# A change to a kernel

A Trainium2 kernel in raw Bass. Each change is traced through the code before it is run; then its result is given, and at the end why.

## The inputs

From the reference program:

~~~python
kernel_name = 'mk_adj_ffn_d1_adj_r2_300630'
_drawn_inputs = setup_inputs
def setup_inputs(seed: int=0):
    np.random.seed(seed)
    _w = jnp.asarray
    def _rec_inputs():
        import jax
        import jax.numpy as jnp
        _gk = jax.random.key(seed)
        x = -0.0002928 + 1 * jax.random.normal(jax.random.fold_in(_gk, 1), (64, 128, 128), jnp.float32)
        _a = jax.random.bernoulli(jax.random.fold_in(_gk, 2), 0.0625, (64, 128, 128))
        adj = _a.astype(jnp.int32)
        return (x, adj)
    x, adj = _rec_inputs()
    def _L0_gnn_setup():
        import jax, jax.numpy as jnp
        import numpy as np
        NEG_INF = -9000000000000000.0
        ALPHA = 0.2
        key = jax.random.key(seed)
        k1, k2, k3, k4 = jax.random.split(key, 4)
        B, N, Fin, Fout = (8, 1024, 128, 128)
        h = jax.random.normal(k1, (B, N, Fin), dtype=jnp.float32)
        adj = jax.random.randint(k2, (B, N, N), 0, 2, dtype=jnp.int32)
        W = jax.random.normal(k3, (Fin, Fout), dtype=jnp.float32) * 0.05
        a = jax.random.normal(k4, (2 * Fout, 1), dtype=jnp.float32) * 0.05
        return {'h': h, 'adj': adj, 'W': W, 'a': a}
    _L0_gnn_all = _L0_gnn_setup()
    _L0_gnn_in = {k: v for k, v in _L0_gnn_all.items() if k in ('W', 'a')}
    del _L0_gnn_all
    def _L0_ffn_setup():
        import jax, jax.numpy as jnp
        import numpy as np
        B, T, D, H, E = (16, 2048, 128, 256, 8)
        key = jax.random.key(seed)
        ks = jax.random.split(key, 5)
        x = jax.random.normal(ks[0], (B, T, D), dtype=jnp.float32)
        gate_w = jax.random.normal(ks[1], (D, E), dtype=jnp.float32) * 0.02
        gate_b = jnp.zeros((E,), dtype=jnp.float32)
        W1 = jax.random.normal(ks[2], (E, D, H), dtype=jnp.float32) * 0.02
        b1 = jnp.zeros((E, H), dtype=jnp.float32)
        W2 = jax.random.normal(ks[3], (E, H, D), dtype=jnp.float32) * 0.02
        b2 = jnp.zeros((E, D), dtype=jnp.float32)
        return {'x': x, 'gate_w': gate_w, 'gate_b': gate_b, 'W1': W1, 'b1': b1, 'W2': W2, 'b2': b2}
    _L0_ffn_all = _L0_ffn_setup()
    _L0_ffn_in = {k: v for k, v in _L0_ffn_all.items() if k in ('gate_w', 'gate_b', 'W1', 'b1', 'W2', 'b2')}
    del _L0_ffn_all
    return {'x': x, 'adj': adj, 'L0_gnn_W': _L0_gnn_in['W'], 'L0_gnn_a': _L0_gnn_in['a'], 'L0_ffn_gate_w': _L0_ffn_in['gate_w'], 'L0_ffn_gate_b': _L0_ffn_in['gate_b'], 'L0_ffn_W1': _L0_ffn_in['W1'], 'L0_ffn_b1': _L0_ffn_in['b1'], 'L0_ffn_W2': _L0_ffn_in['W2'], 'L0_ffn_b2': _L0_ffn_in['b2']}
def setup_inputs(seed=0):
    import zlib
    import numpy as np
    out = dict(_drawn_inputs(seed))
    spreads = {'L0_ffn_gate_b': (0.0, 0.49), 'L0_ffn_b1': (0.0, 0.8), 'L0_ffn_b2': (0.0, 0.365)}
    factors = {'L0_ffn_gate_w': 2.783, 'L0_ffn_W1': 6.515, 'L0_ffn_W2': 5.918}
    for name, (base, spread) in spreads.items():
        noise = np.random.default_rng([zlib.crc32(name.encode()), seed]).standard_normal(out[name].shape)
        drawn = base * np.exp(spread * noise) if base else spread * noise
        out[name] = jnp.asarray(drawn.astype(out[name].dtype))
    for name, factor in factors.items():
        out[name] = (out[name] * factor).astype(out[name].dtype)
    return out
~~~

## The kernel

This version passes the check below. Parts that the changes do not touch are left out, as marked.

~~~python
from contextlib import ExitStack
import concourse.bass as bass
from concourse import mybir
F32 = mybir.dt.float32
F32R = mybir.dt.float32r
BF16 = mybir.dt.bfloat16
I32 = mybir.dt.int32
ALU = mybir.AluOpType
ACT = mybir.ActivationFunctionType
AX_X = mybir.AxisListType.X
P = 128
GB = 8
E = 8
HC = 2
NC = E * (E - 1) // 2
REGION = 65 * P
NT = 64 + NC - 1
WE = P + 8 + 2 + 8
WK = P + 8 + 2
ROW = 133
SHIFT, RSTD, CWA, CWB, TOK = 128, 129, 130, 131, 132
B1 = HC * P
W2C = B1 + HC
B2C = W2C + HC * P
WCOLS = B2C + P
XR = 8
WR = 3
NO_TOKEN = 1 << 20
HALF_MASK = -(2.0 ** 52)
SLOPE = 0.2
XB = 5
WB = 3
BOUNDED = "the table holds numbers of experts, 0 to 7"
EPS = 1e-5
def build(nc, x, adj, W, a, gate_w, gate_b, W1, b1, W2, b2, out, sorted_rows):
    NG = x.shape[0] // GB
    N_GRAPHS = x.shape[0]
# ... lines 38 to 40 left out
    with ExitStack() as ctx:
        def sb(name, shape, dt=F32):
            return ctx.enter_context(nc.sbuf_tensor(name, shape, dt))
        def sem(name):
            return ctx.enter_context(nc.semaphore(name))
        wh_ps = ctx.enter_context(nc.psum_tensor("wh_ps", [P, 3, 512], F32))
        at_ps = ctx.enter_context(nc.psum_tensor("at_ps", [P, 3, 512], F32))
        q_ps = ctx.enter_context(nc.psum_tensor("q_ps", [P, 1024], F32))
# ... lines 49 to 52 left out
        earlier = sb("earlier", [P, P], BF16)
# ... lines 54 to 65 left out
        minus_half = sb("minus_half", [P, 2 * GB])
# ... lines 67 to 75 left out
        b2_raw = sb("b2_raw", [65, E, P])
        b2_part = sb("b2_part", [65, E, P], BF16)
        b2_rest = sb("b2_rest", [65, E, P])
        experts = sb("experts", [P, E, WCOLS])
# ... lines 80 to 83 left out
        bn = sb("bn", [P, 2 * GB, 6])
        stat = sb("stat", [P, 6, 2 * GB])
        minus_mean = sb("minus_mean", [P, GB, 2])
        rstd = sb("rstd", [P, 2, 2 * GB])
        bn_start = sb("bn_start", [P, 4, GB, 6])
        stat_start = sb("stat_start", [P, 5, GB])
        rstd_start = sb("rstd_start", [P, 4, GB])
        xT = sb("xT", [P, GB, P])
        wh = sb("wh", [P, WB, GB, WK + 1])
# ... lines 93 to 125 left out
        consts = sem("consts")
# ... lines 127 to 131 left out
        b2_loaded = sem("b2_loaded")
        centre_ready = sem("centre_ready")
        filled = sem("filled")
        setup_pe = sem("setup_pe")
        setup_act = sem("setup_act")
        b2_step = sem("b2_step")
        start_step = sem("start_step")
        ln_step = sem("ln_step")
        rstd_start_ready = sem("rstd_start_ready")
        rstd_ready = sem("rstd_ready")
        mask_ready = sem("mask_ready")
        xT_done = sem("xT_done")
        xT_ready = sem("xT_ready")
        wh_done = sem("wh_done")
        wh_ready = sem("wh_ready")
# ... lines 147 to 150 left out
        scores_copied = sem("scores_copied")
# ... lines 152 to 155 left out
        probsT_ready = sem("probsT_ready")
# ... lines 157 to 164 left out
        place_step = sem("place_step")
        rows_sorted = sem("rows_sorted")
# ... lines 167 to 179 left out
        o_stored = [sem(f"o_stored{k}") for k in range(XR)]
        LS = 4
        LN = 4
        RT = 20
        PL = 3
        OS = 2
        def bank(ps, g):
            return ps[:, g // 3, :], g % 3
        block = ctx.enter_context(nc.Block())
        @block.sync
        def _(sp):
            def load_x(g):
                if g >= XB:
                    sp.wait_ge(x1_ready, g - XB + 1)
                sp.dma_start(xin[:, g % XB, :, :], x_v[g]).then_inc(x_loaded[g % XB], 16)
            def load_adj(g):
                if g >= 2:
                    sp.wait_ge(mask_ready, g - 1)
                sp.dma_start(adj_sb[:, g % 2, :].rearrange("n (g m) -> n g m", g=GB), adj_v[g])\
                    .then_inc(adj_loaded[g % 2], 16)
# ... lines 200 to 207 left out
            load_adj(1)
            load_x(2)
            sp.dma_start(gb_row[:, :], gate_b.rearrange("(o e) -> o e", o=1).broadcast_to([P, E])).then_inc(gb_loaded, 16)
            sp.dma_start(experts[:, :, 0:B1], W1.rearrange("e d h -> d e h")).then_inc(experts_loaded, 16)
            w2_v = W2.rearrange("e (c p) d -> c p e d", c=HC)
            for c in range(HC):
                sp.dma_start(experts[:, :, W2C + c * P:W2C + (c + 1) * P], w2_v[c]).then_inc(experts_loaded, 16)
            b2_v = b2.rearrange("(o e) d -> o e d", o=1)
            sp.wait_ge(filled, 2)
            for k in range(3):
                sp.dma_start(b2_raw[32 * k:32 * k + 1, :, :], b2_v).then_inc(b2_loaded, 16)
            load_x(3)
            load_x(4)
            for g in range(2, NG):
                load_adj(g)
                if g + 3 < NG:
                    load_x(g + 3)
            sp.dma_start(sorted_rows.rearrange("(c r) w -> r c w", r=REGION)[0:P],
                         no_row[:, None, :].broadcast_to([P, NC, ROW])).then_inc(no_rows_stored, 16)
            sp.wait_ge(no_rows_stored, 16)
            sp.wait_ge(rows_sorted, 16 * N_GRAPHS)
            sp.wait_ge(table_ready, 1)
# ... lines 230 to 237 left out
        def _(pool):
            def rstd_of_start(g):
                pool.wait_ge(start_step, LS * g + LS)
                nc.gpsimd.tensor_tensor(rstd_start[:, g, :], stat_start[:, 4, :], minus_half[:, 0:GB], ALU.pow)\
                    .then_inc(rstd_start_ready, 1)
# ... lines 243 to 255 left out
            nc.gpsimd.affine_select(out=selector[:, :, :], in_=selector_raw[:, :, :], compare_op=ALU.not_equal,
                                    fill=1.0, base=-2 * GB, pattern=[[-1, 2 * GB], [0, P]], channel_multiplier=1)\
                .then_inc(consts, 2)
            nc.gpsimd.memset(wh[:, :, :, WK:WK + 1], 1.0)
            nc.gpsimd.memset(chosen[:, GB, :], 0.0)
            nc.gpsimd.affine_select(out=earlier[:, :], in_=ones_bf[:, 0:P], compare_op=ALU.is_gt, fill=0.0, base=0,
                                    pattern=[[1, P]], channel_multiplier=-1)
# ... lines 263 to 278 left out
            def sort_rows(first, last):
                for t in range(first, last):
                    nc.gpsimd.indirect_dma_start(
                        out=sorted_rows, out_offset=bass.IndirectOffsetOnAxis(ap=pos[:, t:t + 1], axis=0),
                        in_=rows[:, t, :], in_offset=None).then_inc(rows_sorted, 16)
            def rstd_of(i):
                w = GB if i + 4 >= NG else 2 * GB
                pool.wait_ge(ln_step, LN * i + LN)
                if i >= 2:
                    pool.wait_ge(wh_ready, min(i + 3, NG))
                nc.gpsimd.tensor_tensor(rstd[:, i % 2, 0:w], stat[:, 5, 0:w], minus_half[:, 0:w], ALU.pow)\
                    .then_inc(rstd_ready, 1)
            for g in range(1, 4):
                rstd_of_start(g)
            for i in range(NG):
                if i >= 2:
                    pool.wait_ge(place_step, PL * (i - 1))
                    sort_rows((i - 2) * GB, (i - 2) * GB + 4)
                rstd_of(i)
                if i >= 2:
                    sort_rows((i - 2) * GB + 4, (i - 1) * GB)
            for i in range(NG - 2, NG):
                pool.wait_ge(place_step, PL * (i + 1))
                sort_rows(i * GB, (i + 1) * GB)
            for n in range(NT):
                pool.wait_ge(o_step, OS * n + OS)
                nc.gpsimd.indirect_dma_start(
                    out=out_v, out_offset=bass.IndirectOffsetOnAxis(ap=xt[:, n % XR, TOK:TOK + 1].bitcast(I32), axis=0),
# ... lines 307 to 309 left out
        def _(act):
            def make_mask(g):
                act.wait_ge(adj_loaded[g % 2], 16 * (g // 2) + 16)
                if g >= 2:
                    act.wait_ge(scores_done, 2 * (g - 1))
                nc.scalar.activation(mask[:, g % 2, :], adj_sb[:, g % 2, :], ACT.Sign, bias=half_col[:, :], scale=-1.0)\
                    .then_inc(mask_ready, 1)
            def copy_xT(g, h):
                act.wait_ge(xT_done, 2 * g + h + 1)
                if g >= 1:
                    act.wait_ge(wh_done, g)
                nc.scalar.activation(xT[:, 4 * h:4 * h + 4, :].rearrange("d g n -> d (g n)"), q_ps[:, h * 512:(h + 1) * 512],
                                     ACT.Copy).then_inc(xT_ready, 1)
            def copy_wh(g):
                act.wait_ge(wh_done, g + 1)
                if g < 4:
                    act.wait_ge(rstd_start_ready, g + 1)
                    by = rstd_start[:, g, :]
                else:
                    act.wait_ge(rstd_ready, g - 3)
                    by = rstd[:, g % 2, GB:2 * GB]
                if g >= WB:
                    act.wait_ge(attn_done, 3 * (g - WB + 1))
                if g == 0:
                    act.wait_ge(consts, 14)
                for k in range(GB):
                    src, o = bank(wh_ps, k)
                    nc.scalar.activation(wh[:, g % WB, k, 0:WK], src[:, o * WE:o * WE + WK], ACT.Copy, scale=by[:, k:k + 1])
                nc.scalar.activation(x_gate[:, g * GB:g * GB + 6, :].rearrange("n (b k) e -> n b k e", b=2),
                                     wh_ps[:, 0:2, 0:3 * WE].rearrange("n b (k c) -> n b k c", k=3)[:, :, :, WK:WE], ACT.Copy)
                nc.scalar.activation(x_gate[:, g * GB + 6:g * GB + 8, :],
                                     wh_ps[:, 2, 0:2 * WE].rearrange("n (k c) -> n k c", k=2)[:, :, WK:WE], ACT.Copy)\
                    .then_inc(wh_ready, 1)
            def copy_s(g):
                act.wait_ge(s_done, g + 1)
                if g >= 1:
                    act.wait_ge(scores_done, 2 * g)
                nc.scalar.activation(s_rows[:, :], q_ps[0:32, 0:P], ACT.Copy).then_inc(s_ready, 1)
            def copy_scores(g, h):
                act.wait_ge(scores_done, 2 * g + h + 1)
                if g >= 1:
                    act.wait_ge(lrelu_ready, 2 * (g - 1) + h + 1)
                nc.scalar.activation(scores[:, h * 512:(h + 1) * 512], q_ps[:, h * 512:(h + 1) * 512], ACT.Copy)\
                    .then_inc(scores_copied, 1)
# ... lines 354 to 363 left out
            def copy_probsT(g, h):
                act.wait_ge(probsT_done, 2 * g + h + 1)
                if g >= 1 and h == 0:
                    act.wait_ge(attn_done, 3 * g)
                nc.scalar.activation(probsT[:, 4 * h:4 * h + 4, :].rearrange("m g n -> m (g n)"),
                                     q_ps[:, h * 512:(h + 1) * 512], ACT.Copy).then_inc(probsT_ready, 1)
            def exp_router(g):
                act.wait_ge(router_step, RT * g + 5)
                nc.scalar.activation(r_exp[:, :, :], logits[:, g * GB:(g + 1) * GB, :], ACT.Exp).then_inc(router_exp, 1)
            def copy_rank(g):
                act.wait_ge(rank_done, g + 1)
                if g >= 2:
                    act.wait_ge(place_step, PL * (g - 1))
                nc.scalar.activation(rank[:, g % 2, :, :].rearrange("n g c -> n (g c)"), q_ps[:, 0:(GB + 1) * NC], ACT.Copy)\
                    .then_inc(rank_ready, 1)
            act.wait_ge(setup_pe, 2)
            nc.scalar.activation(w_ext[:, 0:P], wh_ps[:, 0, 0:P], ACT.Copy)
            nc.scalar.activation(wT[:, :], wh_ps[:, 0, P:2 * P], ACT.Copy)
            nc.scalar.activation(w_ext[:, WK:WE], wh_ps[:, 0, 2 * P:2 * P + E], ACT.Copy)
# ... lines 383 to 389 left out
            copy_xT(0, 1)
            make_mask(0)
            copy_wh(0)
            copy_s(0)
            copy_scores(0, 0)
            copy_scores(0, 1)
            copy_xT(1, 0)
            copy_xT(1, 1)
            make_mask(1)
            for i in range(NG):
                if 1 <= i and i + 1 < NG:
                    copy_s(i + 1)
                exp(i)
                if 1 <= i and i + 1 < NG:
                    copy_scores(i + 1, 0)
                    copy_scores(i + 1, 1)
                copy_probsT(i, 0)
                copy_probsT(i, 1)
                if i == 0:
                    copy_wh(1)
                    copy_s(1)
                    copy_scores(1, 0)
                    copy_scores(1, 1)
                    copy_xT(2, 0)
                    copy_xT(2, 1)
                if i + 2 < NG:
                    copy_wh(i + 2)
                if i >= 2:
                    copy_rank(i - 2)
                if i >= 1:
                    exp_router(i - 1)
                if i + 3 < NG:
                    copy_xT(i + 3, 0)
                    copy_xT(i + 3, 1)
                if i + 2 < NG:
                    make_mask(i + 2)
            copy_rank(NG - 2)
            exp_router(NG - 1)
            copy_rank(NG - 1)
            act.wait_ge(table_done, 1)
            nc.scalar.activation(tile_rows[0:1, :, :].rearrange("o k n -> o (k n)"), wh_ps[0:1, 2, 0:3 * P], ACT.Copy)\
                .then_inc(table_ready, 1)
# ... lines 432 to 447 left out
            def normalise(n):
                act.wait_ge(xt_loaded[n % XR], 16 * (n // XR) + 16)
                if n >= 2:
                    act.wait_ge(xnT_done, n - 1)
                t = xt[:, n % XR, :]
                nc.scalar.activation(xn[:, n % 2, :], t[:, 0:P], ACT.Identity, bias=t[:, SHIFT:SHIFT + 1],
                                     scale=t[:, RSTD:RSTD + 1]).then_inc(xn_ready, 1)
            normalise(0)
            normalise(1)
            copy_xnT(0)
            normalise(2)
# ... lines 459 to 465 left out
        def _(dve):
            def stats_at_start(g):
                dve.wait_ge(x_loaded[g], 16)
                for k in range(GB):
                    last = nc.vector.bn_stats(bn_start[:, g, k, :], xin[:, g, k, :])
                last.then_inc(start_step, 1)
                if g >= 1:
                    dve.wait_ge(rstd_start_ready, g)
                dve.wait_ge(start_step, LS * g + 1)
                nc.vector.tensor_tensor(stat_start[:, 0, :], bn_start[:, g, :, 1], bn_start[:, g, :, 4], ALU.subtract)
                nc.vector.tensor_tensor(stat_start[:, 1, :], bn_start[:, g, :, 2], bn_start[:, g, :, 5], ALU.add)\
                    .then_inc(start_step, 1)
                dve.wait_ge(start_step, LS * g + 2)
                nc.vector.scalar_tensor_tensor(out=stat_start[:, 2, :], in0=stat_start[:, 0, :], scalar=0.25,
                                               in1=stat_start[:, 0, :], op0=ALU.mult, op1=ALU.mult)
                nc.vector.tensor_scalar(stat_start[:, 3, :], stat_start[:, 1, :], 1.0 / P, EPS, ALU.mult, ALU.add)\
                    .then_inc(start_step, 1)
                dve.wait_ge(start_step, LS * g + 3)
                nc.vector.tensor_tensor(stat_start[:, 4, :], stat_start[:, 2, :], stat_start[:, 3, :], ALU.add)\
                    .then_inc(start_step, 1)
            def split_s(g):
                dve.wait_ge(wh_ready, g + 1)
                if g >= 1:
                    dve.wait_ge(s_done, g)
                cols = wh[:, g % WB, :, P + E:P + E + 2].rearrange("n g w -> n w g")
                nc.vector.tensor_copy(s_cols[:, 0, :, :], cols).then_inc(split_step, 1)
                dve.wait_ge(split_step, 2 * g + 1)
                nc.vector.tensor_tensor(s_cols[:, 1, :, :], cols, s_cols[:, 0, :, :].bitcast(F32), ALU.subtract)\
                    .then_inc(split_step, 1)
# ... lines 495 to 501 left out
            def row_max(g, h):
                dve.wait_ge(lrelu_ready, 2 * g + h + 1)
                nc.vector.tensor_reduce(less_max[:, 4 * h:4 * h + 4],
                                        lrelu[:, h * 512:(h + 1) * 512].rearrange("n (g m) -> n g m", g=4), AX_X, ALU.max,
                                        negate=True).then_inc(max_ready, 1)
            def softmax_shift(g):
                leaky(g, 0)
                leaky(g, 1)
                row_max(g, 0)
                row_max(g, 1)
            def row_sums(g, b):
                n = 3 if b < 2 else 2
                dve.wait_ge(attn_done, 3 * g + b + 1)
                nc.vector.reciprocal(rowinv[:, 3 * b:3 * b + n],
                                     at_ps[:, b, 0:n * (WK + 1)].rearrange("n (k c) -> n k c", k=n)[:, :, WK])\
                    .then_inc(rowinv_ready, 1)
            def x1(g, k):
                if k % 3 == 0:
                    dve.wait_ge(rowinv_ready, 3 * g + k // 3 + 1)
                src, o = bank(at_ps, k)
                last = nc.vector.scalar_tensor_tensor(
                    out=rows[:, g * GB + k, 0:P], in0=src[:, o * (WK + 1):o * (WK + 1) + P],
                    scalar=rowinv[:, k:k + 1], in1=xin[:, g % XB, k, :], op0=ALU.mult, op1=ALU.add)
                if k == GB - 1:
                    last.then_inc(x1_ready, 1)
# ... lines 527 to 535 left out
            def of_x1(i, k):
                if k == 0:
                    dve.wait_ge(x1_ready, i + 1)
                last = nc.vector.bn_stats(bn[:, k, :], rows[:, i * GB + k, 0:P])
                if k == GB - 1 and i + 4 >= NG:
                    last.then_inc(ln_step, 1)
            def of_x(i, k):
# ... lines 543 to 546 left out
                if k == GB - 1:
                    last.then_inc(ln_step, 1)
            def norms(i):
                w = GB if i + 4 >= NG else 2 * GB
                if i >= 1:
                    dve.wait_ge(rstd_ready, i)
                dve.wait_ge(ln_step, LN * i + 1)
                nc.vector.tensor_tensor(stat[:, 0, 0:w], bn[:, 0:w, 1], bn[:, 0:w, 4], ALU.subtract)
                nc.vector.tensor_tensor(stat[:, 1, 0:GB], bn[:, 0:GB, 1], bn[:, 0:GB, 4], ALU.add)
                nc.vector.tensor_tensor(stat[:, 2, 0:w], bn[:, 0:w, 2], bn[:, 0:w, 5], ALU.add).then_inc(ln_step, 1)
                dve.wait_ge(ln_step, LN * i + 2)
                nc.vector.scalar_tensor_tensor(out=stat[:, 3, 0:w], in0=stat[:, 0, 0:w], scalar=0.25, in1=stat[:, 0, 0:w],
                                               op0=ALU.mult, op1=ALU.mult)
                nc.vector.tensor_scalar(minus_mean[:, :, 0], stat[:, 1, 0:GB], -0.5, None, ALU.mult)
                nc.vector.tensor_scalar(stat[:, 4, 0:w], stat[:, 2, 0:w], 1.0 / P, EPS, ALU.mult, ALU.add)\
                    .then_inc(ln_step, 1)
                dve.wait_ge(ln_step, LN * i + 3)
                nc.vector.tensor_tensor(stat[:, 5, 0:w], stat[:, 3, 0:w], stat[:, 4, 0:w], ALU.add).then_inc(ln_step, 1)
            m1, k1, total, p1, e2, p2, k2, df, qa, qb, hi, lo, tri, cls = (small[:, j, :] for j in range(14))
            kk, tt, ex = key[:, :, :], top[:, :, :], r_exp[:, :, :]
            places = place[:, None, :].broadcast_to([P, GB, E])
            def over_e(t):
                return t[:, :, None].broadcast_to([P, GB, E])
            def of(t, g):
                return t[:, g * GB:(g + 1) * GB]
            def step(g, n):
                dve.wait_ge(router_step, RT * g + n)
            def gate_sum(g):
                dve.wait_ge(rstd_ready, g + 1)
                dve.wait_ge(logits_ready, g + 1)
                by = rstd[:, g % 2, 0:GB]
                nc.vector.tensor_tensor(rows[:, g * GB:(g + 1) * GB, SHIFT:RSTD + 1], minus_mean[:, :, :],
                                        by[:, :, None].broadcast_to([P, GB, 2]), ALU.mult)
                nc.vector.tensor_tensor(of(logits, g), of(logits, g), of(x_gate, g), ALU.add).then_inc(router_step, 1)
            def gate_scale(g):
                step(g, 1)
                nc.vector.tensor_tensor(of(logits, g), of(logits, g), over_e(rstd[:, g % 2, 0:GB]), ALU.mult)\
                    .then_inc(router_step, 1)
            def gate_bias(g):
                step(g, 2)
                nc.vector.tensor_tensor(of(logits, g), of(logits, g), gb_row[:, None, :].broadcast_to([P, GB, E]), ALU.add)\
                    .then_inc(router_step, 1)
# ... lines 589 to 645 left out
            def slots(g):
                dve.wait_ge(rank_ready, g + 1)
                nc.vector.tensor_tensor(slot[:, :, :], rank[:, g % 2, 0:GB, :], chosen[:, 0:GB, :], ALU.mult)\
                    .then_inc(place_step, 1)
            def sum_slots(g):
                dve.wait_ge(place_step, PL * g + 1)
                nc.vector.tensor_reduce(pos_f[:, :], slot[:, :, :], AX_X, ALU.add).then_inc(place_step, 1)
            def store_slots(g):
                dve.wait_ge(place_step, PL * g + 2)
                nc.vector.tensor_copy(pos[:, g * GB:(g + 1) * GB], pos_f[:, :]).then_inc(place_step, 1)
            def rows_and_first(i):
                h = i - 1
                row_sums(i, 0)
                x1(i, 0)
                x1(i, 1)
                x1(i, 2)
                row_sums(i, 1)
                gate_sum(h)
                x1(i, 3)
                gate_scale(h)
                x1(i, 4)
                gate_bias(h)
                x1(i, 5)
                row_sums(i, 2)
                gate_max(h)
                x1(i, 6)
                gate_shift(h)
                x1(i, 7)
                first_keys(h)
                gates(i)
                first_place(h)
# ... lines 677 to 720 left out
            nc.vector.memset(b2_raw[:, :, :], 0.0).then_inc(filled, 1)
            dve.wait_ge(consts, 2)
            nc.vector.tensor_scalar(centre[:, :], ident[:, :], -1.0 / P, None, ALU.add).then_inc(centre_ready, 1)
            stats_at_start(0)
            dve.wait_ge(consts, 14)
            dve.wait_ge(gb_loaded, 16)
            stats_at_start(1)
            split_s(0)
            softmax_shift(0)
            for i in range(NG):
                if i == 0:
                    for b in range(3):
                        row_sums(0, b)
                        for k in range(3 * b, min(3 * b + 3, GB)):
                            x1(0, k)
                    gates(0)
                    split_s(1)
                    stats_at_start(2)
                    stats_at_start(3)
                    softmax_shift(1)
                    for k in range(GB):
                        of_x1(0, k)
                    for k in range(GB):
                        of_x(0, k)
                    norms(0)
                    split_s(2)
                else:
                    rows_and_first(i)
                    if i + 1 < NG:
                        softmax_shift(i + 1)
                    if i + 2 < NG:
                        split_s(i + 2)
                    norms_and_second(i)
                if i == 0:
                    nc.vector.memset(experts[:, :, B2C:WCOLS], 0.0).then_inc(b2_step, 1)
                    dve.wait_ge(b2_loaded, 48)
                    dve.wait_ge(b2_step, 1)
                    nc.vector.tensor_copy(b2_part[:, :, :], b2_raw[:, :, :]).then_inc(b2_step, 1)
                    dve.wait_ge(b2_step, 2)
                    nc.vector.tensor_copy(experts[0:1, :, B2C:WCOLS], b2_part[0:1, :, :])
                    nc.vector.tensor_tensor(b2_rest[:, :, :], b2_raw[:, :, :], b2_part[:, :, :], ALU.subtract)\
                        .then_inc(b2_step, 1)
                    dve.wait_ge(b2_step, 3)
                    nc.vector.tensor_copy(b2_part[:, :, :], b2_rest[:, :, :]).then_inc(b2_step, 1)
                    dve.wait_ge(b2_step, 4)
                    nc.vector.tensor_copy(experts[32:33, :, B2C:WCOLS], b2_part[32:33, :, :])
                    nc.vector.tensor_tensor(b2_raw[:, :, :], b2_rest[:, :, :], b2_part[:, :, :], ALU.subtract)\
                        .then_inc(b2_step, 1)
                    dve.wait_ge(b2_step, 5)
                    nc.vector.tensor_copy(experts[64:65, :, B2C:WCOLS], b2_raw[64:65, :, :]).then_inc(b2_step, 1)
            slots(NG - 2)
            sum_slots(NG - 2)
            store_slots(NG - 2)
            gate_sum(NG - 1)
            gate_scale(NG - 1)
            gate_bias(NG - 1)
            gate_max(NG - 1)
# ... lines 778 to 863 left out
        def _(pe):
            def keep_busy(count):
                for _ in range(count):
                    nc.tensor.matmul(q_ps[:, 0:512], ones_bf[:, 0:P], ones_bf[:, :], start=True, stop=True)
# ... lines 868 to 878 left out
            def turn_x(g):
                pe.wait_ge(x_loaded[g % XB], 16 * (g // XB) + 16)
                for h in range(2):
                    if g == 1:
                        pe.wait_ge(scores_copied, 1 + h)
                    elif g == 2:
                        pe.wait_ge(scores_copied, 3 + h)
                    elif g == 3:
                        pe.wait_ge(xT_ready, 5 + h)
                    elif g >= 4:
                        pe.wait_ge(probsT_ready, 2 * (g - 3) + 1 + h)
                        if g >= 5 and h == 0:
                            pe.wait_ge(rank_ready, g - 4)
                    for k in range(4 * h, 4 * h + 4):
                        last = nc.tensor.transpose(q_ps[:, k * P:(k + 1) * P], xin[:, g % XB, k, :], ident[:, :])
                    last.then_inc(xT_done, 1)
            def project(g):
                if g >= 1:
                    pe.wait_ge(wh_ready, g)
                else:
                    pe.wait_ge(setup_act, 3)
                for k in range(GB):
                    if k % 4 == 0:
                        pe.wait_ge(xT_ready, 2 * g + 1 + k // 4)
                    dst, o = bank(wh_ps, k)
                    last = nc.tensor.matmul(dst[:, o * WE:(o + 1) * WE], xT[:, k, :], w_ext[:, :], start=True, stop=True)
                last.then_inc(wh_done, 1)
            def score(g):
                pe.wait_ge(split_step, 2 * g + 2)
                if g == 0:
                    pe.wait_ge(consts, 6)
                if g == 0:
                    pe.wait_ge(xT_ready, 2)
                elif g == 1:
                    pe.wait_ge(probsT_ready, 2)
                elif g + 1 < NG:
                    pe.wait_ge(xT_ready, 2 * (g + 2))
                else:
                    pe.wait_ge(probsT_ready, 2 * (g - 1))
                    pe.wait_ge(rank_ready, g - 3)
                nc.tensor.transpose(q_ps[0:32, 0:P], s_cols[:, :, :, :].bitcast(F32).rearrange("n h w g -> n (h w g)"),
                                    ident[:, :]).then_inc(s_done, 1)
                pe.wait_ge(s_ready, g + 1)
                pe.wait_ge(mask_ready, g + 1)
                for h in range(2):
                    cols = slice(h * 512, (h + 1) * 512)
                    nc.tensor.matmul(q_ps[:, cols], mask_rows[:, :], ones_bf[0:32, :], start=True, stop=False)
                    nc.tensor.matmul(q_ps[:, cols], mask_diag[:, :], mask[:, g % 2, cols], start=False, stop=False)
                    nc.tensor.matmul(q_ps[:, cols], s_rows[:, :],
                                     selector[:, h * 4:(h + 1) * 4, :].rearrange("k g m -> k (g m)"), start=False, stop=False)
                    for k in range(h * 4, (h + 1) * 4):
                        last = nc.tensor.matmul(q_ps[:, k * P:(k + 1) * P], selector[:, GB + k, :], s_rows[:, :],
                                                start=False, stop=(k % 4 == 3))
                    last.then_inc(scores_done, 1)
            def attend(g):
                for h in range(2):
                    pe.wait_ge(exp_ready, 2 * g + 1 + h)
                    if g == 0:
                        pe.wait_ge(xT_ready, 3 + h)
                    else:
                        pe.wait_ge(scores_copied, 2 * min(g + 1, NG - 1) + 1 + h)
                    for k in range(4 * h, 4 * h + 4):
                        last = nc.tensor.transpose(q_ps[:, k * P:(k + 1) * P], probs[:, k, :], ident[:, :])
                    last.then_inc(probsT_done, 1)
                if g >= 1:
                    pe.wait_ge(logits_ready, g)
                for h in range(2):
                    pe.wait_ge(probsT_ready, 2 * g + 1 + h)
                    for k in range(4 * h, 4 * h + 4):
                        dst, o = bank(at_ps, k)
                        last = nc.tensor.matmul(dst[:, o * (WK + 1):(o + 1) * (WK + 1)], probsT[:, k, :], wh[:, g % WB, k, :],
                                                start=True, stop=True)
                        if k in (2, 5, 7):
                            last.then_inc(attn_done, 1)
# ... lines 953 to 964 left out
                    .then_inc(rank_done, 1)
            turn_x(0)
            project(0)
            keep_busy(8)
            score(0)
            turn_x(1)
            project(1)
            keep_busy(8)
            for i in range(NG):
                if 1 <= i and i + 1 < NG:
                    score(i + 1)
                attend(i)
                if i == 0:
                    score(1)
                    turn_x(2)
                    project(2)
                if i >= 2:
                    count_ranks(i - 2)
                if i + 3 < NG:
# ... lines 984 to 1011 left out
            def down(n, chosen_pair):
                pe.wait_ge(hid_ready, n + 1)
                if n == 0:
                    pe.wait_ge(b2_step, 6)
                    pe.wait_ge(experts_loaded, 48)
                if n >= 2:
                    pe.wait_ge(o_step, OS * (n - 1))
# ... lines 1019 to 1040 left out
_INS = ["x", "adj", "L0_gnn_W", "L0_gnn_a", "L0_ffn_gate_w", "L0_ffn_gate_b", "L0_ffn_W1", "L0_ffn_b1", "L0_ffn_W2",
        "L0_ffn_b2"]
def kernel(**inputs):
# ... lines 1044 to 1048 left out
    for name in _INS:
        v = np.ascontiguousarray(inputs[name])
        arrays[f"in_{name}"] = v
        args.append(nc.dram_tensor(f"in_{name}", v.shape, mybir.dt.from_np(v.dtype), kind="ExternalInput").ap())
    out = nc.dram_tensor("out_x", inputs["x"].shape, F32, kind="ExternalOutput").ap()
    sorted_rows = nc.dram_tensor("sorted_rows", (NC * REGION, ROW), F32, kind="Internal").ap()
# ... lines 1055 to 1058 left out
~~~

## The check

Each version is built for the chip and then run in the instruction-level simulator with its race detector on. The run must end, and the outputs must be finite and agree with the reference within bounds. A version can fail by a data race, a semaphore race, a deadlock, NaN or inf, wrong values, a read of memory that it has not written, or a refusal by the build. The simulator fills memory that was never written with NaN and refuses most reads of bytes that still belong to an earlier tile.

## Change 1, to the kernel above

~~~diff
--- before.py
+++ after.py
@@ -84,6 +84,9 @@
         bn = sb("bn", [P, 2 * GB, 6])
         stat = sb("stat", [P, 6, 2 * GB])
         minus_mean = sb("minus_mean", [P, GB, 2])
+        log_var = sb("log_var", [P, 2 * GB])
+        rough = sb("rough", [P, 2 * GB])
+        newton = sb("newton", [P, 3, 2 * GB])
         rstd = sb("rstd", [P, 2, 2 * GB])
         bn_start = sb("bn_start", [P, 4, GB, 6])
         stat_start = sb("stat_start", [P, 5, GB])
@@ -138,7 +141,9 @@
         start_step = sem("start_step")
         ln_step = sem("ln_step")
         rstd_start_ready = sem("rstd_start_ready")
-        rstd_ready = sem("rstd_ready")
+        log_ready = sem("log_ready")
+        rough_ready = sem("rough_ready")
+        rstd_step = sem("rstd_step")
         mask_ready = sem("mask_ready")
         xT_done = sem("xT_done")
         xT_ready = sem("xT_ready")
@@ -180,6 +185,7 @@
         o_stored = [sem(f"o_stored{k}") for k in range(XR)]
         LS = 4
         LN = 4
+        RS = 4
         RT = 20
         PL = 3
         OS = 2
@@ -208,20 +214,21 @@
             load_adj(1)
             load_x(2)
             sp.dma_start(gb_row[:, :], gate_b.rearrange("(o e) -> o e", o=1).broadcast_to([P, E])).then_inc(gb_loaded, 16)
+            load_x(3)
+            b2_v = b2.rearrange("(o e) d -> o e d", o=1)
+            sp.wait_ge(filled, 2)
+            for k in range(3):
+                sp.dma_start(b2_raw[32 * k:32 * k + 1, :, :], b2_v).then_inc(b2_loaded, 16)
+            load_adj(2)
+            load_x(4)
             sp.dma_start(experts[:, :, 0:B1], W1.rearrange("e d h -> d e h")).then_inc(experts_loaded, 16)
             w2_v = W2.rearrange("e (c p) d -> c p e d", c=HC)
             for c in range(HC):
                 sp.dma_start(experts[:, :, W2C + c * P:W2C + (c + 1) * P], w2_v[c]).then_inc(experts_loaded, 16)
-            b2_v = b2.rearrange("(o e) d -> o e d", o=1)
-            sp.wait_ge(filled, 2)
-            for k in range(3):
-                sp.dma_start(b2_raw[32 * k:32 * k + 1, :, :], b2_v).then_inc(b2_loaded, 16)
-            load_x(3)
-            load_x(4)
-            for g in range(2, NG):
+            for g in range(3, NG):
                 load_adj(g)
-                if g + 3 < NG:
-                    load_x(g + 3)
+                if g + 2 < NG:
+                    load_x(g + 2)
             sp.dma_start(sorted_rows.rearrange("(c r) w -> r c w", r=REGION)[0:P],
                          no_row[:, None, :].broadcast_to([P, NC, ROW])).then_inc(no_rows_stored, 16)
             sp.wait_ge(no_rows_stored, 16)
@@ -256,7 +263,6 @@
             nc.gpsimd.affine_select(out=selector[:, :, :], in_=selector_raw[:, :, :], compare_op=ALU.not_equal,
                                     fill=1.0, base=-2 * GB, pattern=[[-1, 2 * GB], [0, P]], channel_multiplier=1)\
                 .then_inc(consts, 2)
-            nc.gpsimd.memset(wh[:, :, :, WK:WK + 1], 1.0)
             nc.gpsimd.memset(chosen[:, GB, :], 0.0)
             nc.gpsimd.affine_select(out=earlier[:, :], in_=ones_bf[:, 0:P], compare_op=ALU.is_gt, fill=0.0, base=0,
                                     pattern=[[1, P]], channel_multiplier=-1)
@@ -281,25 +287,28 @@
                     nc.gpsimd.indirect_dma_start(
                         out=sorted_rows, out_offset=bass.IndirectOffsetOnAxis(ap=pos[:, t:t + 1], axis=0),
                         in_=rows[:, t, :], in_offset=None).then_inc(rows_sorted, 16)
-            def rstd_of(i):
-                w = GB if i + 4 >= NG else 2 * GB
-                pool.wait_ge(ln_step, LN * i + LN)
-                if i >= 2:
-                    pool.wait_ge(wh_ready, min(i + 3, NG))
-                nc.gpsimd.tensor_tensor(rstd[:, i % 2, 0:w], stat[:, 5, 0:w], minus_half[:, 0:w], ALU.pow)\
-                    .then_inc(rstd_ready, 1)
             for g in range(1, 4):
                 rstd_of_start(g)
-            for i in range(NG):
-                if i >= 2:
-                    pool.wait_ge(place_step, PL * (i - 1))
-                    sort_rows((i - 2) * GB, (i - 2) * GB + 4)
-                rstd_of(i)
-                if i >= 2:
-                    sort_rows((i - 2) * GB + 4, (i - 1) * GB)
-            for i in range(NG - 2, NG):
-                pool.wait_ge(place_step, PL * (i + 1))
-                sort_rows(i * GB, (i + 1) * GB)
+            nc.gpsimd.memset(experts[:, :, B2C:WCOLS], 0.0).then_inc(b2_step, 1)
+            pool.wait_ge(b2_loaded, 48)
+            pool.wait_ge(b2_step, 1)
+            nc.gpsimd.tensor_copy(b2_part[:, :, :], b2_raw[:, :, :]).then_inc(b2_step, 1)
+            pool.wait_ge(b2_step, 2)
+            nc.gpsimd.tensor_copy(experts[0:1, :, B2C:WCOLS], b2_part[0:1, :, :]).then_inc(b2_step, 1)
+            pool.wait_ge(b2_step, 3)
+            nc.gpsimd.tensor_tensor(b2_rest[:, :, :], b2_raw[:, :, :], b2_part[:, :, :], ALU.subtract).then_inc(b2_step, 1)
+            pool.wait_ge(b2_step, 4)
+            nc.gpsimd.tensor_copy(b2_part[:, :, :], b2_rest[:, :, :]).then_inc(b2_step, 1)
+            pool.wait_ge(b2_step, 5)
+            nc.gpsimd.tensor_copy(experts[32:33, :, B2C:WCOLS], b2_part[32:33, :, :]).then_inc(b2_step, 1)
+            pool.wait_ge(b2_step, 6)
+            nc.gpsimd.tensor_tensor(b2_raw[:, :, :], b2_rest[:, :, :], b2_part[:, :, :], ALU.subtract).then_inc(b2_step, 1)
+            pool.wait_ge(b2_step, 7)
+            nc.gpsimd.tensor_copy(experts[64:65, :, B2C:WCOLS], b2_raw[64:65, :, :]).then_inc(b2_step, 1)
+            pool.wait_ge(b2_step, 8)
+            for g in range(NG):
+                pool.wait_ge(place_step, PL * (g + 1))
+                sort_rows(g * GB, (g + 1) * GB)
             for n in range(NT):
                 pool.wait_ge(o_step, OS * n + OS)
                 nc.gpsimd.indirect_dma_start(
@@ -326,12 +335,10 @@
                     act.wait_ge(rstd_start_ready, g + 1)
                     by = rstd_start[:, g, :]
                 else:
-                    act.wait_ge(rstd_ready, g - 3)
+                    act.wait_ge(rstd_step, RS * (g - 4) + RS)
                     by = rstd[:, g % 2, GB:2 * GB]
                 if g >= WB:
                     act.wait_ge(attn_done, 3 * (g - WB + 1))
-                if g == 0:
-                    act.wait_ge(consts, 14)
                 for k in range(GB):
                     src, o = bank(wh_ps, k)
                     nc.scalar.activation(wh[:, g % WB, k, 0:WK], src[:, o * WE:o * WE + WK], ACT.Copy, scale=by[:, k:k + 1])
@@ -367,6 +374,12 @@
                     act.wait_ge(attn_done, 3 * g)
                 nc.scalar.activation(probsT[:, 4 * h:4 * h + 4, :].rearrange("m g n -> m (g n)"),
                                      q_ps[:, h * 512:(h + 1) * 512], ACT.Copy).then_inc(probsT_ready, 1)
+            def rough_rstd(i):
+                w = GB if i + 4 >= NG else 2 * GB
+                act.wait_ge(ln_step, LN * i + LN)
+                nc.scalar.activation(log_var[:, 0:w], stat[:, 5, 0:w], ACT.Ln).then_inc(log_ready, 1)
+                act.wait_ge(log_ready, i + 1)
+                nc.scalar.activation(rough[:, 0:w], log_var[:, 0:w], ACT.Exp, scale=-0.5).then_inc(rough_ready, 1)
             def exp_router(g):
                 act.wait_ge(router_step, RT * g + 5)
                 nc.scalar.activation(r_exp[:, :, :], logits[:, g * GB:(g + 1) * GB, :], ACT.Exp).then_inc(router_exp, 1)
@@ -376,6 +389,7 @@
                     act.wait_ge(place_step, PL * (g - 1))
                 nc.scalar.activation(rank[:, g % 2, :, :].rearrange("n g c -> n (g c)"), q_ps[:, 0:(GB + 1) * NC], ACT.Copy)\
                     .then_inc(rank_ready, 1)
+            nc.scalar.preload_act_table_set("natural_log_exp_and_others")
             act.wait_ge(setup_pe, 2)
             nc.scalar.activation(w_ext[:, 0:P], wh_ps[:, 0, 0:P], ACT.Copy)
             nc.scalar.activation(wT[:, :], wh_ps[:, 0, P:2 * P], ACT.Copy)
@@ -390,39 +404,38 @@
             copy_xT(0, 1)
             make_mask(0)
             copy_wh(0)
+            copy_xT(1, 0)
+            copy_xT(1, 1)
             copy_s(0)
+            copy_wh(1)
             copy_scores(0, 0)
             copy_scores(0, 1)
-            copy_xT(1, 0)
-            copy_xT(1, 1)
+            copy_xT(2, 0)
+            copy_xT(2, 1)
             make_mask(1)
             for i in range(NG):
-                if 1 <= i and i + 1 < NG:
+                if i + 1 < NG:
                     copy_s(i + 1)
                 exp(i)
-                if 1 <= i and i + 1 < NG:
+                if i + 1 < NG:
                     copy_scores(i + 1, 0)
                     copy_scores(i + 1, 1)
                 copy_probsT(i, 0)
                 copy_probsT(i, 1)
-                if i == 0:
-                    copy_wh(1)
-                    copy_s(1)
-                    copy_scores(1, 0)
-                    copy_scores(1, 1)
-                    copy_xT(2, 0)
-                    copy_xT(2, 1)
+                if i >= 1:
+                    rough_rstd(i - 1)
                 if i + 2 < NG:
                     copy_wh(i + 2)
                 if i >= 2:
                     copy_rank(i - 2)
-                if i >= 1:
-                    exp_router(i - 1)
                 if i + 3 < NG:
                     copy_xT(i + 3, 0)
                     copy_xT(i + 3, 1)
+                if i >= 1:
+                    exp_router(i - 1)
                 if i + 2 < NG:
                     make_mask(i + 2)
+            rough_rstd(NG - 1)
             copy_rank(NG - 2)
             exp_router(NG - 1)
             copy_rank(NG - 1)
@@ -452,6 +465,7 @@
                 t = xt[:, n % XR, :]
                 nc.scalar.activation(xn[:, n % 2, :], t[:, 0:P], ACT.Identity, bias=t[:, SHIFT:SHIFT + 1],
                                      scale=t[:, RSTD:RSTD + 1]).then_inc(xn_ready, 1)
+            nc.scalar.preload_act_table(ACT.Gelu)
             normalise(0)
             normalise(1)
             copy_xnT(0)
@@ -548,8 +562,6 @@
                     last.then_inc(ln_step, 1)
             def norms(i):
                 w = GB if i + 4 >= NG else 2 * GB
-                if i >= 1:
-                    dve.wait_ge(rstd_ready, i)
                 dve.wait_ge(ln_step, LN * i + 1)
                 nc.vector.tensor_tensor(stat[:, 0, 0:w], bn[:, 0:w, 1], bn[:, 0:w, 4], ALU.subtract)
                 nc.vector.tensor_tensor(stat[:, 1, 0:GB], bn[:, 0:GB, 1], bn[:, 0:GB, 4], ALU.add)
@@ -562,6 +574,25 @@
                     .then_inc(ln_step, 1)
                 dve.wait_ge(ln_step, LN * i + 3)
                 nc.vector.tensor_tensor(stat[:, 5, 0:w], stat[:, 3, 0:w], stat[:, 4, 0:w], ALU.add).then_inc(ln_step, 1)
+            def exact_1(i):
+                w = GB if i + 4 >= NG else 2 * GB
+                dve.wait_ge(rough_ready, i + 1)
+                nc.vector.tensor_tensor(newton[:, 0, 0:w], stat[:, 5, 0:w], rough[:, 0:w], ALU.mult).then_inc(rstd_step, 1)
+            def exact_2(i):
+                w = GB if i + 4 >= NG else 2 * GB
+                dve.wait_ge(rstd_step, RS * i + 1)
+                nc.vector.tensor_tensor(newton[:, 1, 0:w], newton[:, 0, 0:w], rough[:, 0:w], ALU.mult).then_inc(rstd_step, 1)
+            def exact_3(i):
+                w = GB if i + 4 >= NG else 2 * GB
+                dve.wait_ge(rstd_step, RS * i + 2)
+                nc.vector.tensor_scalar(newton[:, 2, 0:w], newton[:, 1, 0:w], -0.5, 1.5, ALU.mult, ALU.add)\
+                    .then_inc(rstd_step, 1)
+            def exact_4(i):
+                w = GB if i + 4 >= NG else 2 * GB
+                dve.wait_ge(rstd_step, RS * i + 3)
+                if i >= 2 and i + 2 < NG:
+                    dve.wait_ge(wh_ready, i + 3)
+                nc.vector.tensor_tensor(rstd[:, i % 2, 0:w], newton[:, 2, 0:w], rough[:, 0:w], ALU.mult).then_inc(rstd_step, 1)
             m1, k1, total, p1, e2, p2, k2, df, qa, qb, hi, lo, tri, cls = (small[:, j, :] for j in range(14))
             kk, tt, ex = key[:, :, :], top[:, :, :], r_exp[:, :, :]
             places = place[:, None, :].broadcast_to([P, GB, E])
@@ -572,7 +603,7 @@
             def step(g, n):
                 dve.wait_ge(router_step, RT * g + n)
             def gate_sum(g):
-                dve.wait_ge(rstd_ready, g + 1)
+                dve.wait_ge(rstd_step, RS * g + RS)
                 dve.wait_ge(logits_ready, g + 1)
                 by = rstd[:, g % 2, 0:GB]
                 nc.vector.tensor_tensor(rows[:, g * GB:(g + 1) * GB, SHIFT:RSTD + 1], minus_mean[:, :, :],
@@ -656,9 +687,13 @@
             def rows_and_first(i):
                 h = i - 1
                 row_sums(i, 0)
+                exact_1(h)
                 x1(i, 0)
+                exact_2(h)
                 x1(i, 1)
+                exact_3(h)
                 x1(i, 2)
+                exact_4(h)
                 row_sums(i, 1)
                 gate_sum(h)
                 x1(i, 3)
@@ -722,11 +757,17 @@
             dve.wait_ge(consts, 2)
             nc.vector.tensor_scalar(centre[:, :], ident[:, :], -1.0 / P, None, ALU.add).then_inc(centre_ready, 1)
             stats_at_start(0)
+            nc.vector.memset(wh[:, :, :, WK:WK + 1], 1.0)
+            stats_at_start(1)
+            split_s(0)
+            stats_at_start(2)
+            split_s(1)
+            for h in range(2):
+                leaky(0, h)
+                row_max(0, h)
+            stats_at_start(3)
             dve.wait_ge(consts, 14)
             dve.wait_ge(gb_loaded, 16)
-            stats_at_start(1)
-            split_s(0)
-            softmax_shift(0)
             for i in range(NG):
                 if i == 0:
                     for b in range(3):
@@ -734,43 +775,27 @@
                         for k in range(3 * b, min(3 * b + 3, GB)):
                             x1(0, k)
                     gates(0)
-                    split_s(1)
-                    stats_at_start(2)
-                    stats_at_start(3)
-                    softmax_shift(1)
+                else:
+                    rows_and_first(i)
+                if i + 1 < NG:
+                    softmax_shift(i + 1)
+                if i + 2 < NG:
+                    split_s(i + 2)
+                if i == 0:
                     for k in range(GB):
                         of_x1(0, k)
                     for k in range(GB):
                         of_x(0, k)
                     norms(0)
-                    split_s(2)
                 else:
-                    rows_and_first(i)
-                    if i + 1 < NG:
-                        softmax_shift(i + 1)
-                    if i + 2 < NG:
-                        split_s(i + 2)
                     norms_and_second(i)
-                if i == 0:
-                    nc.vector.memset(experts[:, :, B2C:WCOLS], 0.0).then_inc(b2_step, 1)
-                    dve.wait_ge(b2_loaded, 48)
-                    dve.wait_ge(b2_step, 1)
-                    nc.vector.tensor_copy(b2_part[:, :, :], b2_raw[:, :, :]).then_inc(b2_step, 1)
-                    dve.wait_ge(b2_step, 2)
-                    nc.vector.tensor_copy(experts[0:1, :, B2C:WCOLS], b2_part[0:1, :, :])
-                    nc.vector.tensor_tensor(b2_rest[:, :, :], b2_raw[:, :, :], b2_part[:, :, :], ALU.subtract)\
-                        .then_inc(b2_step, 1)
-                    dve.wait_ge(b2_step, 3)
-                    nc.vector.tensor_copy(b2_part[:, :, :], b2_rest[:, :, :]).then_inc(b2_step, 1)
-                    dve.wait_ge(b2_step, 4)
-                    nc.vector.tensor_copy(experts[32:33, :, B2C:WCOLS], b2_part[32:33, :, :])
-                    nc.vector.tensor_tensor(b2_raw[:, :, :], b2_rest[:, :, :], b2_part[:, :, :], ALU.subtract)\
-                        .then_inc(b2_step, 1)
-                    dve.wait_ge(b2_step, 5)
-                    nc.vector.tensor_copy(experts[64:65, :, B2C:WCOLS], b2_raw[64:65, :, :]).then_inc(b2_step, 1)
             slots(NG - 2)
             sum_slots(NG - 2)
             store_slots(NG - 2)
+            exact_1(NG - 1)
+            exact_2(NG - 1)
+            exact_3(NG - 1)
+            exact_4(NG - 1)
             gate_sum(NG - 1)
             gate_scale(NG - 1)
             gate_bias(NG - 1)
@@ -880,12 +905,10 @@
                 pe.wait_ge(x_loaded[g % XB], 16 * (g // XB) + 16)
                 for h in range(2):
                     if g == 1:
+                        pe.wait_ge(xT_ready, 1 + h)
+                    elif g == 2:
                         pe.wait_ge(scores_copied, 1 + h)
-                    elif g == 2:
-                        pe.wait_ge(scores_copied, 3 + h)
-                    elif g == 3:
-                        pe.wait_ge(xT_ready, 5 + h)
-                    elif g >= 4:
+                    elif g >= 3:
                         pe.wait_ge(probsT_ready, 2 * (g - 3) + 1 + h)
                         if g >= 5 and h == 0:
                             pe.wait_ge(rank_ready, g - 4)
@@ -907,11 +930,7 @@
                 pe.wait_ge(split_step, 2 * g + 2)
                 if g == 0:
                     pe.wait_ge(consts, 6)
-                if g == 0:
-                    pe.wait_ge(xT_ready, 2)
-                elif g == 1:
-                    pe.wait_ge(probsT_ready, 2)
-                elif g + 1 < NG:
+                if g + 1 < NG:
                     pe.wait_ge(xT_ready, 2 * (g + 2))
                 else:
                     pe.wait_ge(probsT_ready, 2 * (g - 1))
@@ -933,10 +952,7 @@
             def attend(g):
                 for h in range(2):
                     pe.wait_ge(exp_ready, 2 * g + 1 + h)
-                    if g == 0:
-                        pe.wait_ge(xT_ready, 3 + h)
-                    else:
-                        pe.wait_ge(scores_copied, 2 * min(g + 1, NG - 1) + 1 + h)
+                    pe.wait_ge(scores_copied, 2 * min(g + 1, NG - 1) + 1 + h)
                     for k in range(4 * h, 4 * h + 4):
                         last = nc.tensor.transpose(q_ps[:, k * P:(k + 1) * P], probs[:, k, :], ident[:, :])
                     last.then_inc(probsT_done, 1)
@@ -965,19 +981,16 @@
                     .then_inc(rank_done, 1)
             turn_x(0)
             project(0)
-            keep_busy(8)
-            score(0)
+            keep_busy(4)
             turn_x(1)
             project(1)
-            keep_busy(8)
+            score(0)
+            turn_x(2)
+            project(2)
             for i in range(NG):
-                if 1 <= i and i + 1 < NG:
+                if i + 1 < NG:
                     score(i + 1)
                 attend(i)
-                if i == 0:
-                    score(1)
-                    turn_x(2)
-                    project(2)
                 if i >= 2:
                     count_ranks(i - 2)
                 if i + 3 < NG:
@@ -1012,7 +1025,7 @@
             def down(n, chosen_pair):
                 pe.wait_ge(hid_ready, n + 1)
                 if n == 0:
-                    pe.wait_ge(b2_step, 6)
+                    pe.wait_ge(b2_step, 8)
                     pe.wait_ge(experts_loaded, 48)
                 if n >= 2:
                     pe.wait_ge(o_step, OS * (n - 1))
~~~

### Trace

1. Hunks in order.
 - New SBUF `log_var`, `rough` (64 B per partition each) and `newton` (192 B). Semaphore `rstd_ready` becomes `log_ready`, `rough_ready`, `rstd_step`; `RS = 4`.
 - SP reorders the x, b2, adj and expert loads.
 - Pool loses the `wh` ones memset and `rstd_of`, gains the b2 split, and sorts each group after it.
 - ACT: `copy_wh` waits on `rstd_step` and loses `consts, 14`. `rough_rstd` and table preloads are added; the prologue and loop are reordered.
 - DVE: `norms` loses its `rstd_ready` wait; `exact_1..4` are added; the ones memset and earlier stats move into the prologue; the b2 block leaves.
 - PE: waits in `turn_x`, `score`, `attend` change, the prologue is reordered, and `down` waits for `b2_step` 8.

2. SP, NG = 8. x(2), x(3), x(4) need no slot wait since XB = 5. `load_adj(2)` waits `mask_ready` 1. The loop g = 3..7 loads adj 3..7 and, while g + 2 < 8, x(5), x(6), x(7). Each index is loaded once. `load_x(5)` waits `x1_ready` 1, as slot 0 requires. The `filled` wait comes after x(3), and the DVE b2_raw memset precedes every DVE wait on x, so `stats_at_start(3)` cannot starve.

3. Can the prologue deadlock or overwrite q_ps early?
 - PE: turn_x(0), project(0) (waits `xT_ready` 1, 2), keep_busy on bank 0 after both copies. turn_x(1) waits `xT_ready` 1 + h. project(1) waits `wh_ready` 1 and `xT_ready` 3, 4.
 - ACT matches: copy_xT(0), mask(0), copy_wh(0), copy_xT(1) (`xT_done` 3, 4; `wh_done` 1).
 - score(0) waits `split_step` 2 and `xT_ready` 4, so bank 0 is drained. ACT then does copy_s(0), copy_wh(1) (`wh_done` 2, already issued before score(0)), copy_scores(0).
 - turn_x(2) waits `scores_copied` 1, 2; copy_xT(2) needs `wh_done` 2; project(2) needs `wh_ready` 2 and `xT_ready` 5, 6.
 Each wait is fed by an instruction ahead of it, and each q_ps bank is rewritten only after its ACT copy.

4. DVE prologue: stats 0, memset, stats 1, split_s(0) (`wh_ready` 1), stats 2 (`rstd_start_ready` 2), split_s(1) (`wh_ready` 2, `s_done` 1), leaky/row_max(0). copy_wh(1) needs `rstd_start_ready` 2, which comes from stats 1, ahead of split_s(0). copy_wh(2) in ACT trip 0 uses stats 2. Nothing circular. The interleaved `leaky`, `row_max` keep the order h = 0, 1 for both counters.

5. Loop trip 0. score(1): `split_step` 4, `xT_ready` 6. attend(0): `scores_copied` 3 + h, supplied by copy_scores(1, h), which needs `lrelu_ready` 1 + h from the prologue. turn_x(3): `probsT_ready` 1 + h. Trip 1's score(2) needs `xT_ready` 8, copied in trip 0, and split_s(2), which DVE reaches after softmax_shift(1). At the last trip, attend(7) waits `scores_copied` 15 + h; 16 are produced. These meet.

6. Who writes `wh[..., WK]` before attend(0)? `nc.vector.memset(wh[:, :, :, WK:WK + 1], 1.0)` carries no increment. Later DVE work increments `max_ready`, ACT exp precedes `exp_ready`, and PE waits for that. The Trainium skill calls the VectorE queue strict FIFO, but also warns that a same-engine read-after-write is unsafe; here the reader is PE, many signalled DVE instructions later. In particular, `split_s(0)` waits `wh_ready` and then `split_step` 1, after the memset. The same retirement is what `last.then_inc(start_step, 1)` uses for eight bn_stats. ACT writes columns 0..137 of each k and the memset only column 138, so the two, now unordered, share no byte; split_s reads 136..137.

7. What went with `consts, 14` in copy_wh? The ones column was one dependent. PE score(0) keeps its own `consts, 6`; whether selector and masks all lie below 6 is in lines left out. DVE still waits 14 before `gates(0)`, so `chosen` and `earlier` reach count_ranks ordered through DVE.

8. Newton chain, i = 0: norms(0) brings `ln_step` to 4; ACT Ln, then `log_ready` 1, Exp with scale -0.5, `rough_ready` 1. exact_1 → v·y, exact_2 → v·y², exact_3 → 1.5 - 0.5·v·y², exact_4 → y times that. `rstd_step` goes 1, 2, 3, 4, each awaited by the next reader. The formula is the reciprocal-root iteration; the skill's exp error of 165 ULP leaves little after one step.

9. Does dropping `rstd_ready` from norms allow `stat[:, 5]` to be rewritten under a reader? norms(1) follows rows_and_first(1), whose exact_1(0) waited `rough_ready` 1, so Ln(0) and Exp(0) are complete, and exact_1(0) has read on DVE. Likewise Ln(1) waits `ln_step` 8, reached after exact_4(0), so `rough` is free. Closed by that order.

10. `rstd` reuse: exact_4(2) writes slot 0, all 16 columns; copy_wh(4) reads columns 8..15 of slot 0. `dve.wait_ge(wh_ready, i + 3)` gives 5, hence copy_wh(4) has finished. That copy is in ACT trip 2 and needs `rstd_step` 4, produced in DVE trip 1, so no cycle. exact_4(3) waits 6. For i ≥ 4, w is 8 and the upper half is untouched; exact_4(6), exact_4(7) need no wait. copy_wh(7) needs `rstd_step` 16, exact_4(3), in DVE trip 4, before ACT trip 5 requires it.

11. Does rough_rstd stall ACT? In ACT trip i it waits norms(i-1), in DVE trip i-1. That needs exp_router(i-2) and, if slots are there, rank(i-3), both in ACT trip i-1. The delayed exp_router(i-1) follows copy_xT(i+3), which needs `rank_ready` i-1 from copy_rank(i-2), issued just before. Last: rough_rstd(7) waits 32, and exp_router(6) is already past. The body of norms_and_second is left out.

12. b2 on Pool: increments 1..8 run memset, part, row 0, rest, part again, row 32, raw, row 64; each successor waits the exact preceding count. `b2_part` is overwritten after 4, with row 0 copied at 3. `b2_raw` is rewritten after 6. All operands are SBUF. `down` waits 8. Sorting follows with `PL * (g + 1)`, covering all 64 columns; before and in that loop Pool waits on nothing that needs sorting.

13. Preloads: the skill names `natural_log_exp_and_others` as holding exp and ln; what the builder does with a preload is not stated.

14. No fault was found. The riskiest new access is exact_4's rewrite of `rstd` under ACT's `copy_wh`, closed by `dve.wait_ge(wh_ready, i + 3)`. Residual doubt lies in the left-out constants behind `consts, 6` and the preload calls. The forecast is that the check passes.

Verdict before the run: it passes the check (chance of passing: 83 in 100).

### Result

The version passed the check. It also gave the right result on a Trainium2 chip.

## Why change 1 passed

A near version failed with a data race:

~~~text
RaceCondition: Serialization hazard (Pool instruction with Q7 core 0 reading SBUF partitions 64-79 then Pool instruction with Q7 core 4 reading SBUF partitions 64-79): the earlier instruction is Pool instruction #49 and engine Pool is only synchronized with Pool instructions through #48 when the current instruction issues; two Q7 cores both reading, or both writing, the same 16 SBUF partitions at the same time can corrupt data and hang the Pool engine (seen on trn2 hardware). Make the Pool engine wait for the earlier instruction's completion before it issues the current one.
Earlier instruction:
[cut]
~~~

From that version to this one:

~~~diff
--- before.py
+++ after.py
@@ -306,4 +306,5 @@
             pool.wait_ge(b2_step, 7)
             nc.gpsimd.tensor_copy(experts[64:65, :, B2C:WCOLS], b2_raw[64:65, :, :]).then_inc(b2_step, 1)
+            pool.wait_ge(b2_step, 8)
             for g in range(NG):
                 pool.wait_ge(place_step, PL * (g + 1))
@@ -389,4 +390,5 @@
                 nc.scalar.activation(rank[:, g % 2, :, :].rearrange("n g c -> n (g c)"), q_ps[:, 0:(GB + 1) * NC], ACT.Copy)\
                     .then_inc(rank_ready, 1)
+            nc.scalar.preload_act_table_set("natural_log_exp_and_others")
             act.wait_ge(setup_pe, 2)
             nc.scalar.activation(w_ext[:, 0:P], wh_ps[:, 0, 0:P], ACT.Copy)
@@ -464,4 +466,5 @@
                 nc.scalar.activation(xn[:, n % 2, :], t[:, 0:P], ACT.Identity, bias=t[:, SHIFT:SHIFT + 1],
                                      scale=t[:, RSTD:RSTD + 1]).then_inc(xn_ready, 1)
+            nc.scalar.preload_act_table(ACT.Gelu)
             normalise(0)
             normalise(1)
~~~

The change moves the b2 split to Pool. Its last instruction there, `nc.gpsimd.tensor_copy(experts[64:65, :, B2C:WCOLS], b2_raw[64:65, :, :])`, starts at partition 64, so Q7 core 0 reads partitions 64-79. An instruction whose operands start at partition 0 gives those partitions to core 4. The deciding rule comes from the message: two Q7 cores must not both read, or both write, the same 16 partitions at once. The GPSIMD page supports its base: consecutive Pool instructions are not a barrier between cores.

`pool.wait_ge(b2_step, 8)`, directly after that copy, makes Pool wait for the copy's own increment. The next wait, `place_step`, is incremented by DVE and says nothing about the copy. The near version lacks this line. Its message fits exactly: earlier instruction #49 has core 0 on 64-79, and Pool is synchronized only through #48, as `pool.wait_ge(b2_step, 7)` would leave it. So #49 is likely this copy; the later instruction, cut off, is likely the first `indirect_dma_start` of `sort_rows`.

The one copy that starts at partition 32 is followed in the same way by `pool.wait_ge(b2_step, 6)`.

The trace in hindsight. The forecast was right. Step 12 comes closest to the deciding point: "each successor waits the exact preceding count". It checks data order among the b2 buffers, but does not name Pool's own wait for 8 or the core overlap which that wait prevents, and step 14 ranks the `rstd` rewrite as riskiest instead. Steps 6, 7 and 11 lean partly on left-out lines (`exp`, the setup behind `consts, 6`, `norms_and_second`), and step 13 on unstated builder behaviour. The pass settles the doubts about `consts, 6` and the preload calls for this build and check; the right result on the chip agrees.

To carry over. When work moves onto Pool with operands starting at a partition other than 0, check that Pool waits for each such instruction's own completion before its next instruction touches those partitions through other cores. A wait on another engine's semaphore does not by itself show this.
